# A change to a kernel

A Trainium2 kernel in raw Bass for eight cores. Each change is traced through the code before it is run; then its result is given, and at the end why.

## The inputs

From the reference program:

~~~python
kernel_name = 'mk_seq_postln_d1_jaxref_2048_572356'
def setup_inputs(seed: int = 0):
    np.random.seed(seed)
    _w = jnp.asarray
    def _L0_attn_setup():
        import jax, jax.numpy as jnp
        import numpy as np
        D_MODEL = 2048
        NHEAD = 16
        LN_EPS = 1e-05
        key = jax.random.key(seed)
        ks = jax.random.split(key, 6)
        scale = 1.0 / np.sqrt(D_MODEL)
        return {'x': jax.random.normal(ks[0], (4, 4096, D_MODEL), dtype=jnp.float32), 'Wq': jax.random.normal(ks[1], (D_MODEL, D_MODEL), dtype=jnp.float32) * scale, 'Wv': jax.random.normal(ks[2], (D_MODEL, D_MODEL), dtype=jnp.float32) * scale, 'Wg': jax.random.normal(ks[3], (D_MODEL, D_MODEL), dtype=jnp.float32) * scale, 'Wo': jax.random.normal(ks[4], (D_MODEL, D_MODEL), dtype=jnp.float32) * scale, 'beta': jnp.full((NHEAD,), -0.2, dtype=jnp.float32), 'ln_g': jnp.ones((D_MODEL,), dtype=jnp.float32), 'ln_b': jnp.zeros((D_MODEL,), dtype=jnp.float32)}
    _L0_attn_in = _L0_attn_setup()
    def _L0_ffn_setup():
        import jax, jax.numpy as jnp
        import numpy as np
        HIDDEN = 2048
        INTER = 8192
        BATCH, LOCAL_SEQ = (2, 4096)
        key = jax.random.key(seed)
        k1, k2, k3 = jax.random.split(key, 3)
        h_shard = jax.random.normal(k1, (BATCH, LOCAL_SEQ, HIDDEN), dtype=jnp.float32)
        w_gate_up = jax.random.normal(k2, (2 * INTER, HIDDEN), dtype=jnp.float32) * 0.02
        w_down = jax.random.normal(k3, (HIDDEN, INTER), dtype=jnp.float32) * 0.02
        return {'h_shard': h_shard, 'w_gate_up': w_gate_up, 'w_down': w_down}
    _L0_ffn_in = _L0_ffn_setup()
    _d = {
        "L0_attn_x": _L0_attn_in["x"],
        "L0_attn_Wq": _L0_attn_in["Wq"],
        "L0_attn_Wv": _L0_attn_in["Wv"],
        "L0_attn_Wg": _L0_attn_in["Wg"],
        "L0_attn_Wo": _L0_attn_in["Wo"],
        "L0_attn_beta": _L0_attn_in["beta"],
        "L0_attn_ln_g": _L0_attn_in["ln_g"],
        "L0_attn_ln_b": _L0_attn_in["ln_b"],
        "L0_ffn_w_gate_up": _L0_ffn_in["w_gate_up"],
        "L0_ffn_w_down": _L0_ffn_in["w_down"],
    }
    _x0 = _d["L0_attn_x"]
    _d["L0_attn_x"] = jax.random.normal(jax.random.fold_in(jax.random.key(seed), 1), (4, 2048, 2048), dtype=_x0.dtype)
    del _x0
    return _d
~~~

## The kernel

This version passes the check below.

~~~python
import contextlib
import numpy as np
import concourse.bass as bass
import concourse.mybir as mybir
from concourse.bass_utils import run_bass_kernel_spmd
F32 = mybir.dt.float32
BF16 = mybir.dt.bfloat16
AF = mybir.ActivationFunctionType
ALU = mybir.AluOpType
AX = mybir.AxisListType
AP = bass.AP
D = 2048
TOK = 1024
INTER = 8192
H = 16
KT = D // 128
NCH = TOK // 128
NT = 512
NPAIR = INTER // 128
WP = 8
NW = NPAIR // WP
EPS = 1e-5
NWARM = 14
NPAN = 3 * KT - 12
RING = 8
GURING = 4
KB = 1024
BLOCKS = [(0, 2), (2, 7), (7, 16)]
SIDE0 = [[], [(2, 3), (3, 5), (5, 7)], [(7, 9), (9, 11), (11, 13), (13, 15), (15, 16)]]
PANELS = [4, 2, 1]
def sum_count(b, side, g):
    return g // 2 + 1 + 4 * side if b == 0 else 12 + 24 * (b - 1) + 8 * side + g + 1
def bank_of(g):
    return g % 6
def panel_slot(i):
    return i % RING
def panel_count(i):
    return i // RING + 1
def unit_of(u):
    return (u % 4, u // 4) if u < 8 else (u // 2, u % 2)
def pair_done(j):
    return 4 + j + 1 if j < 4 else 2 * j + 2
def last_pieces(ci):
    whole = [(n * 512, 512, n) for n in range(4)]
    return whole if ci < NCH - 1 else whole[:3] + [(1536, 256, 3), (1792, 256, 3)]
ROW_CUTS = (0, 640, 1216, D)
def build_program():
    nc = bass.Bass("TRN2", target_bir_lowering=False)
    dram = lambda n, sh: nc.dram_tensor(n, sh, F32, kind="ExternalInput").ap()
    x_t = dram("x_t", [128, KT * TOK])
    x_loc = dram("x_loc", [TOK, D])
    x_car = dram("x_car", [TOK, D])
    cflag = dram("cflag", [1, 1])
    wq0 = dram("wq0", [128, KT * 512])
    wq12 = dram("wq12", [128, 2 * KT * 512])
    wpan = dram("wpan", [NPAN * 128, KT * 128])
    wo = dram("wo", [128, KT * D])
    wgu = dram("wgu", [NPAIR * 128, 2 * KT * 128])
    wd = dram("wd", [NW * 4 * 128, WP * 512])
    beta16 = dram("beta16", [1, H])
    lng_col = dram("lng_col", [128, KT])
    lnb_col = dram("lnb_col", [128, KT])
    out_loc = nc.dram_tensor("out_loc", [TOK, D], F32, kind="ExternalOutput").ap()
    es = contextlib.ExitStack()
    sem = lambda n: es.enter_context(nc.semaphore(n))
    small = lambda n, sh, dt: es.enter_context(nc.sbuf_tensor(n, sh, dt))
    arena = small("arena", [128, 192 * KB // 4], F32)
    base = nc.sbuf_base - 192 * KB
    RA, RB, RC, RD = base, base + 32 * KB, base + 64 * KB, base + 128 * KB
    at = lambda n, sh, dt, off: nc.alloc_sbuf_tensor_at(n, sh, dt, offset=off)
    act = at("act", [128, NCH * D], BF16, RA)
    x_f = at("x_f", [128, 2 * TOK], F32, RA)
    w_f = at("w_f", [128, 2 * 512], F32, RA + 8 * KB)
    xT = at("xT", [128, KT * TOK], BF16, RB)
    gu = at("gu", [128, GURING * 2 * D], BF16, RB)
    wo_s = at("wo_s", [128, KT * D], BF16, RC)
    xcar = at("xcar", [128, NCH * D], BF16, RC + 32 * KB)
    hbuf = at("hbuf", [128, 2 * WP * TOK], BF16, RC)
    wd_s = at("wd_s", [128, 4 * WP * 512], BF16, RC + 32 * KB)
    ring = at("ring", [128, RING * KT * 128], BF16, RD)
    part = [at("part01", [128, 16 * NT], F32, RD + 32 * KB), at("part2", [128, 8 * NT], F32, RC)]
    ring2 = at("ring2", [128, KT * 512], BF16, RC + 16 * KB)
    gate = at("gate", [128, 8 * TOK], BF16, RD + 32 * KB)
    st = at("st", [128, TOK], F32, RD + 48 * KB)
    sq = at("sq", [128, TOK], F32, RD + 52 * KB)
    s1 = at("s1", [128, TOK], F32, RD + 56 * KB)
    s2 = at("s2", [128, TOK], F32, RD + 60 * KB)
    acc = at("acc", [128, NCH * D], F32, RD)
    atmp = small("atmp", [128, 2 * TOK], F32)
    abase = nc.sbuf_base - 8 * KB
    xb = at("xb", [128, 2 * D], BF16, abase)
    xsq = at("xsq", [128, 256], F32, abase)
    sil = small("sil", [128, 2 * NT], F32)
    warm = at("warm", [128, NT], BF16, nc.sbuf_base - 4 * KB)
    wr = at("wr", [128, 128], F32, nc.sbuf_base - 4 * KB)
    junk = at("junk", [128, 2 * NT], F32, nc.sbuf_base - 4 * KB)
    ones = small("ones", [128, 128], F32)
    lng = small("lng", [128, KT], F32)
    lnb = small("lnb", [128, KT], F32)
    lam = small("lam", [128, H], F32)
    ll = small("ll", [128, H], F32)
    cfl = small("cfl", [128, 1], F32)
    rcol = small("rcol", [128, NCH], F32)
    wred = small("wred", [128, NCH * H], BF16)
    x0s = small("x0s", [128, KT], BF16)
    ecol = small("ecol", [128, H * KT], BF16)
    epsc = small("epsc", [128, 1], F32)
    bns = small("bns", [128, 2 * 24], F32)
    mv = small("mv", [128, 2 * 2], F32)
    rn = small("rn", [128, 2 * 2], F32)
    fs = small("fs", [128, 2 * 16], F32)
    fm = small("fm", [128, 2 * 2], F32)
    fv = small("fv", [128, 2], F32)
    fe = small("fe", [128, 2], F32)
    fr = small("fr", [128, 2 * 2], F32)
    P = [es.enter_context(nc.psum_tensor(f"p{i}", [128, 512], F32)) for i in range(8)]
    def act_k(k, n2=None):
        if n2 is None:
            return AP(act, k * 128, [[NCH * D, 128], [D, NCH], [1, 128]])
        return AP(act, n2 * 4 * D + k * 128, [[NCH * D, 128], [D, 4], [1, 128]])
    def as_chunks(t, width, off, n):
        return AP(t, off, [[width, 128], [128, n], [1, 128]])
    d_small = sem("d_small")
    d_h = [sem(f"d_h{k}") for k in range(2)]
    d_st = [[sem(f"d_st{b}_{i}") for i in range(len(p))] for b, p in enumerate(SIDE0)]
    d_ws = [[[sem(f"d_w{b}_{e}_{i}") for i in range(4 // PANELS[b])] for e in (1, 2)] for b in range(3)]
    d_ring = [sem(f"d_ring{i}") for i in range(RING)]
    d_car, d_wo = sem("d_car"), sem("d_wo")
    d_xr = [sem(f"d_xr{i}") for i in range(NCH)]
    d_tr = [sem(f"d_tr{i}") for i in range(NCH)]
    d_gu = [sem(f"d_gu{i}") for i in range(GURING)]
    d_wd = [sem(f"d_wd{i}") for i in range(5)]
    d_out = sem("d_out")
    s_st, s_grp, s_z, s_lst, s_wo = sem("s_st"), sem("s_grp"), sem("s_z"), sem("s_lst"), sem("s_wo")
    s_gate, s_up, s_dn = sem("s_gate"), sem("s_up"), sem("s_dn")
    s_iota, s_fsc = sem("s_iota"), sem("s_fsc")
    s_castw, s_pact, s_table = sem("s_castw"), sem("s_pact"), sem("s_table")
    s_lam, s_ll, s_wexp, s_qev, s_col = sem("s_lam"), sem("s_ll"), sem("s_wexp"), sem("s_qev"), sem("s_col")
    s_sq, s_mu, s_std, s_aff, s_gsil = sem("s_sq"), sem("s_mu"), sem("s_std"), sem("s_aff"), sem("s_gsil")
    s_std2, s_xb, s_fsil = sem("s_std2"), sem("s_xb"), sem("s_fsil")
    s_fsq, s_fstd, s_on2 = sem("s_fsq"), sem("s_fstd"), sem("s_on2")
    s_warm, s_castx, s_pdve = sem("s_warm"), sem("s_cast"), sem("s_pdve")
    s_x0, s_wmul, s_wred, s_e, s_scan = sem("s_x0"), sem("s_wmul"), sem("s_wred"), sem("s_e"), sem("s_scan")
    s_y, s_s1, s_s2, s_msq, s_var = sem("s_y"), sem("s_s1"), sem("s_s2"), sem("s_msq"), sem("s_var")
    s_rstd, s_ln1, s_ar, s_a, s_y2 = sem("s_rstd"), sem("s_ln1"), sem("s_ar"), sem("s_a"), sem("s_y2")
    s_wev, s_bn, s_mv, s_rs2, s_nm2 = sem("s_wev"), sem("s_bn"), sem("s_mv"), sem("s_rs2"), sem("s_nm2")
    s_accn, s_fh, s_dacc = sem("s_accn"), sem("s_fh"), sem("s_dacc")
    s_fsum, s_fmean, s_fvar, s_fsq5 = sem("s_fsum"), sem("s_fmean"), sem("s_fvar"), sem("s_fsq5")
    s_frs, s_fnm, s_on1 = sem("s_frs"), sem("s_fnm"), sem("s_on1")
    def part_of(side, g):
        t = part[side // 2]
        return t, (8 if side == 2 else 16) * NT, (8 * (side % 2) + g) * NT
    blk = es.enter_context(nc.Block())
    @blk.sync
    def _(sy):
        for k in range(2):
            sy.dma_start(x_f[:, k * TOK:(k + 1) * TOK], x_t[:, k * TOK:(k + 1) * TOK]).then_inc(d_h[k], 16)
        sy.wait_ge(s_st, 64)
        sy.dma_start(lam[:, :], AP(beta16.tensor, 0, [[0, 128], [1, H]])).then_inc(d_small, 16)
        sy.dma_start(cfl[:, :], AP(cflag.tensor, 0, [[0, 128], [1, 1]])).then_inc(d_small, 16)
        sy.dma_start(lng[:, :], lng_col).then_inc(d_small, 16)
        sy.dma_start(lnb[:, :], lnb_col).then_inc(d_small, 16)
        for ci in (2, 3, 0, 1, 4, 5, 6, 7):
            if ci < 4:
                sy.wait_ge(s_grp, {2: 60, 3: 64, 0: 68, 1: 72}[ci])
            elif ci == 4:
                sy.wait_ge(s_y2, 12)
            elif ci == 5:
                sy.wait_ge(s_y2, 16)
            sy.dma_start(acc[:, ci * D:(ci + 1) * D],
                         x_loc[ci * 128:(ci + 1) * 128, :]).then_inc(d_xr[ci], 16)
        for c in range(NCH):
            sy.wait_ge(s_wo, 4 * (c + 1))
            sy.wait_ge(s_xb, c + 1)
            sy.dma_start_transpose(AP(act, c * D, [[NCH * D, 128], [128, KT], [1, 128]]),
                                   xb[:, (c % 2) * D:(c % 2 + 1) * D]).then_inc(d_tr[c], 16)
        for ci in range(NCH):
            for e in range(2):
                sy.wait_ge(s_on1, 2 * ci + e + 1)
                sy.dma_start(out_loc[ci * 128:(ci + 1) * 128, ROW_CUTS[e]:ROW_CUTS[e + 1]],
                             acc[:, ci * D + ROW_CUTS[e]:ci * D + ROW_CUTS[e + 1]]).then_inc(d_out, 16)
        sy.wait_ge(d_out, 16 * 3 * NCH)
    @blk.gpsimd
    def _(g):
        def startup(b, i):
            k0, k1 = SIDE0[b][i]
            g.dma_start(xT[:, k0 * TOK:k1 * TOK], x_t[:, k0 * TOK:k1 * TOK]).then_inc(d_st[b][i], 16)
            g.dma_start(ring[:, k0 * 512:k1 * 512], wq0[:, k0 * 512:k1 * 512]).then_inc(d_st[b][i], 16)
        def other_side(b, side, i):
            k0, k1 = BLOCKS[b]
            n = PANELS[b] * (k1 - k0) * 128
            o = k0 * 512 + i * n
            dst = ring[:, KT * 512 + o:KT * 512 + o + n] if side == 1 else ring2[:, o:o + n]
            src = wq12[:, (side - 1) * KT * 512 + o:(side - 1) * KT * 512 + o + n]
            g.dma_start(dst, src).then_inc(d_ws[b][side - 1][i], 16)
        def panel(i):
            s = panel_slot(i)
            if i >= 8:
                g.wait_ge(s_grp, 2 * (i - 8) + 2)
            else:
                g.wait_ge(s_st, 56 if i < 4 else 64)
            g.dma_start(ring[:, s * D:(s + 1) * D],
                        wpan[i * 128:(i + 1) * 128, :]).then_inc(d_ring[s], 16)
        def carry(c):
            g.dma_start(xcar[:, c * D:(c + 1) * D],
                        x_car[c * 128:(c + 1) * 128, :]).then_inc(d_car, 16)
        for b in range(3):
            for i in range(len(SIDE0[b])):
                startup(b, i)
            for side in (1, 2):
                for i in range(4 // PANELS[b]):
                    other_side(b, side, i)
            if b == 0:
                g.iota(rcol[:, :], [[-128, NCH]], base=TOK - 1, channel_multiplier=-1,
                       allow_small_or_imprecise_dtypes=True)
                g.memset(epsc[:, :], EPS).then_inc(s_iota, 1)
        g.memset(fs[:, :], 0.0).then_inc(s_fsc, 1)
        g.wait_ge(s_fsc, 1)
        for m in range(2):
            g.memset(fs[:, m * 16 + 15:m * 16 + 16], EPS * D * D).then_inc(s_fsc, 1)
        g.memset(ones[:, :], 1.0).then_inc(s_iota, 1)
        for i in range(4):
            panel(i)
        for c in range(4):
            carry(c)
        panel(4)
        for c in range(4, NCH):
            carry(c)
        for i in range(5, NPAN):
            panel(i)
            if i % 2 == 1:
                k = (i - 5) // 2
                if k == 0:
                    g.wait_ge(s_pdve, sum_count(2, 2, 7))
                if k == 8:
                    g.wait_ge(s_z, 1)
                g.dma_start(wo_s[:, k * D:(k + 1) * D], wo[:, k * D:(k + 1) * D]).then_inc(d_wo, 16)
        g.wait_ge(s_grp, 72)
        for j in range(NPAIR):
            if j >= GURING:
                g.wait_ge(s_up, pair_done(j - GURING))
            g.dma_start(gu[:, (j % GURING) * 2 * D:(j % GURING + 1) * 2 * D],
                        wgu[j * 128:(j + 1) * 128, :]).then_inc(d_gu[j % GURING], 16)
            if j >= WP and j % 2 == 0:
                si = (j - WP) // 2
                if si == 0:
                    g.wait_ge(s_wo, 32)
                if si >= 4:
                    g.wait_ge(s_dn, 8 * (si - 4) + 8)
                g.dma_start(wd_s[:, (si % 4) * WP * 512:(si % 4 + 1) * WP * 512],
                            wd[si * 128:(si + 1) * 128, :]).then_inc(d_wd[si % 4], 16)
        for n in (0, 1, 3, 2):
            si = 4 * (NW - 1) + n
            if n < 3:
                g.wait_ge(s_dn, 8 * (si - 4) + 8)
                g.dma_start(wd_s[:, n * WP * 512:(n + 1) * WP * 512],
                            wd[si * 128:(si + 1) * 128, :]).then_inc(d_wd[n], 16)
            else:
                g.wait_ge(s_up, pair_done(60))
                g.dma_start(gu[:, 0:WP * 512],
                            wd[si * 128:(si + 1) * 128, :]).then_inc(d_wd[4], 16)
    @blk.tensor
    def _(t):
        t.wait_ge(s_warm, 1)
        for _ in range(NWARM):
            t.matmul(P[7][:, :], warm[:, 0:128], warm[:, :], start=True, stop=True)
        def startup_mm(b, side, g, k):
            p, n2 = g // 2, g % 2
            k0, k1 = BLOCKS[b]
            if side == 0:
                w = ring[:, k * 512 + p * 128:k * 512 + (p + 1) * 128]
            else:
                o = k0 * 512 + (p * (k1 - k0) + k - k0) * 128
                w = ring[:, KT * 512 + o:KT * 512 + o + 128] if side == 1 else ring2[:, o:o + 128]
            return t.matmul(P[g][:, :], w, xT[:, k * TOK + n2 * NT:k * TOK + (n2 + 1) * NT],
                            start=(k == k0), stop=(k == k1 - 1))
        def startup_bank(b, side, g):
            if side == 0 and b == 0:
                return
            b0, side0 = (b, side - 1) if side else (b - 1, 2)
            if b0 == 0 and g % 2:
                t.wait_ge(s_pact, g // 2 + 1 + 4 * side0)
            else:
                t.wait_ge(s_pdve, sum_count(b0, side0, g))
        for b in range(3):
            for k in range(*BLOCKS[b]):
                if b == 0:
                    t.wait_ge(s_castw, k + 1)
                    t.wait_ge(s_castx, 2 * k + 1)
                for i, (k0, k1) in enumerate(SIDE0[b]):
                    if k == k0:
                        t.wait_ge(d_st[b][i], 32)
                for g in ([0, 2, 4, 6, 1, 3, 5, 7] if k == 0 else range(8)):
                    if b == 0 and g == 1:
                        t.wait_ge(s_castx, 2 * k + 2)
                    if k == BLOCKS[b][0]:
                        startup_bank(b, 0, g)
                    mm = startup_mm(b, 0, g, k)
                    if k == BLOCKS[b][1] - 1:
                        mm.then_inc(s_st, 1)
            for side in (1, 2):
                for g in range(8):
                    if g % (2 * PANELS[b]) == 0:
                        t.wait_ge(d_ws[b][side - 1][g // (2 * PANELS[b])], 16)
                    startup_bank(b, side, g)
                    for k in range(*BLOCKS[b]):
                        mm = startup_mm(b, side, g, k)
                    mm.then_inc(s_st, 1)
        def panel_group(i, g, n2):
            s = panel_slot(i)
            for k in range(KT):
                mm = t.matmul(P[bank_of(g)][:, :],
                              ring[:, s * D + k * 128:s * D + (k + 1) * 128],
                              xT[:, k * TOK + n2 * NT:k * TOK + (n2 + 1) * NT],
                              start=(k == 0), stop=(k == KT - 1))
            mm.then_inc(s_grp, 1)
        def bank_free(g):
            old = g - 6
            if old < 0:
                t.wait_ge(s_pdve, sum_count(2, 2, g))
            elif old < 8:
                t.wait_ge(s_qev, old + 1)
            elif old < 40:
                t.wait_ge(s_scan, 2 * ((old - 8) // 2) + (2 if old % 2 == 0 else 1))
            else:
                t.wait_ge(s_gsil, old - 40 + 1)
        for i in range(4):
            t.wait_ge(d_ring[panel_slot(i)], 16 * panel_count(i))
            for n2 in range(2):
                g = 2 * i + n2
                bank_free(g)
                panel_group(i, g, n2)
        t.wait_ge(d_car, 16 * NCH)
        t.wait_ge(s_wred, 1)
        t.wait_ge(s_pdve, sum_count(2, 2, 6))
        for dt in range(KT):
            for c in range(NCH):
                mm = t.matmul(P[6][:, dt * H:(dt + 1) * H],
                              xcar[:, c * D + dt * 128:c * D + (dt + 1) * 128],
                              wred[:, c * H:(c + 1) * H],
                              start=(c == 0), stop=(c == NCH - 1))
        mm.then_inc(s_z, 1)
        for h in range(H):
            i = 4 + h
            t.wait_ge(d_ring[panel_slot(i)], 16 * panel_count(i))
            for e in range(2):
                g = 8 + 2 * h + e
                bank_free(g)
                if e == 1:
                    t.wait_ge(s_col, h + 1)
                panel_group(i, g, 1 - e)
        for dt in range(KT):
            i = 20 + dt
            t.wait_ge(d_ring[panel_slot(i)], 16 * panel_count(i))
            for e in range(2):
                g = 40 + 2 * dt + e
                bank_free(g)
                if dt == 0 and e == 1:
                    t.wait_ge(s_col, H + 1)
                panel_group(i, g, 1 - e)
            if dt in (1, 2):
                f = dt - 1
                if f == 0:
                    t.wait_ge(s_iota, 2)
                    t.wait_ge(s_pdve, sum_count(2, 2, 7))
                    t.wait_ge(s_e, H)
                    t.wait_ge(s_s1, H)
                    t.wait_ge(s_s2, H - 1)
                else:
                    t.wait_ge(s_mu, 1)
                    t.wait_ge(s_var, 1)
                t.matmul(P[6][:, :], ones[:, :], s1[:, f * NT:(f + 1) * NT], start=True, stop=True)
                t.matmul(P[7][:, :], ones[:, :], s2[:, f * NT:(f + 1) * NT],
                         start=True, stop=True).then_inc(s_lst, 1)
        def wo_mm(ci, n, k):
            return t.matmul(P[(4 * ci + n) % 8][:, :],
                            act[:, ci * D + k * 128:ci * D + (k + 1) * 128],
                            wo_s[:, k * D + n * 512:k * D + (n + 1) * 512],
                            start=(k == 0), stop=(k == KT - 1))
        t.wait_ge(d_wo, 16 * KT)
        for n in range(4):
            t.wait_ge(s_gsil, [27, 28, 29, 30][n])
            for k in range(KT - 1):
                t.wait_ge(s_y2, k + 1)
                wo_mm(0, n, k)
        t.wait_ge(s_y2, KT)
        for n in range(4):
            wo_mm(0, n, KT - 1).then_inc(s_wo, 1)
        for ci in range(1, NCH):
            for n in range(4):
                idx = 4 * ci + n
                if idx >= 8:
                    t.wait_ge(s_wev, idx - 7)
                elif idx == 6:
                    t.wait_ge(s_mu, 2)
                    t.wait_ge(s_var, 2)
                for k in range(KT):
                    mm = wo_mm(ci, n, k)
                mm.then_inc(s_wo, 1)
        def unit(u):
            j, n2 = unit_of(u)
            off = (j % GURING) * 2 * D
            gb, ub = P[u % 2], P[2 + u % 2]
            t.wait_ge(d_gu[j % GURING], 16 * (j // GURING + 1))
            if u == 0 or u == 4:
                for c in range(u, u + 4):
                    t.wait_ge(d_tr[c], 16)
            if u < 2:
                t.wait_ge(s_wev, 25 + u)
            else:
                t.wait_ge(s_fsil, u - 1)
            for k in range(KT):
                mm = t.matmul(gb[:, :], gu[:, off + k * 128:off + (k + 1) * 128],
                              AP(act, n2 * 4 * D + k * 128, [[NCH * D, 128], [D, 4], [1, 128]]),
                              start=(k == 0), stop=(k == KT - 1))
            mm.then_inc(s_gate, 1)
            if u < 2:
                t.wait_ge(s_wev, 27 + u)
            else:
                t.wait_ge(s_fh, u - 1)
            for k in range(KT):
                mm = t.matmul(ub[:, :], gu[:, off + D + k * 128:off + D + (k + 1) * 128],
                              AP(act, n2 * 4 * D + k * 128, [[NCH * D, 128], [D, 4], [1, 128]]),
                              start=(k == 0), stop=(k == KT - 1))
            mm.then_inc(s_up, 1)
        def down_mm(w, q, ci, kk, rhs):
            hoff = (w % 2) * WP * TOK + kk * TOK + ci * 128
            return t.matmul(P[4 + q % 4][:, :], hbuf[:, hoff:hoff + 128], rhs,
                            start=(kk == 0), stop=(kk == WP - 1))
        for w in range(NW):
            for jj in range(WP):
                for e in range(2):
                    u = 2 * (w * WP + jj) + e
                    unit(u)
                if w == 0:
                    continue
                for pc in range(4 * jj, 4 * jj + 4):
                    n, ci = pc // 8, pc % 8
                    q = 32 * (w - 1) + pc
                    si = 4 * (w - 1) + n
                    if pc == 0:
                        t.wait_ge(s_fh, 16 * w)
                    if ci == 0:
                        t.wait_ge(d_wd[n], 16 * (si // 4 + 1))
                    if q < 4:
                        t.wait_ge(s_wev, 32)
                    else:
                        t.wait_ge(s_dacc, q - 3)
                    for kk in range(WP):
                        off = n * WP * 512 + kk * 512
                        mm = down_mm(w - 1, q, ci, kk, wd_s[:, off:off + 512])
                    mm.then_inc(s_dn, 1)
        w = NW - 1
        def last_rhs(n, kk, c0, cw):
            if n == 3:
                return gu[:, kk * 512 + c0 % 512:kk * 512 + c0 % 512 + cw]
            return wd_s[:, n * WP * 512 + kk * 512:n * WP * 512 + (kk + 1) * 512]
        for ci in range(NCH):
            for pi, (c0, cw, n) in enumerate(last_pieces(ci)):
                q = 32 * w + 4 * ci + pi
                if ci == 0:
                    t.wait_ge(d_wd[4 if n == 3 else n], 16 if n == 3 else 16 * NW)
                if q == 32 * w:
                    t.wait_ge(s_fh, 16 * NW)
                t.wait_ge(s_dacc, q - 3)
                for kk in range(WP):
                    hoff = (w % 2) * WP * TOK + kk * TOK + ci * 128
                    mm = t.matmul(P[4 + q % 4][:, 0:cw], hbuf[:, hoff:hoff + 128],
                                  last_rhs(n, kk, c0, cw), start=(kk == 0), stop=(kk == WP - 1))
                mm.then_inc(s_dn, 1)
    @blk.scalar
    def _(sc):
        for k in range(2):
            sc.dma_start(w_f[:, k * 512:(k + 1) * 512], wq0[:, k * 512:(k + 1) * 512]).then_inc(d_h[k], 16)
        sc.wait_ge(s_warm, 1)
        sc.activation(junk[:, 512:513], warm[:, 0:1], AF.Copy).then_inc(s_table, 1)
        for k in range(2):
            sc.wait_ge(d_h[k], 32)
            sc.activation(ring[:, k * 512:(k + 1) * 512], w_f[:, k * 512:(k + 1) * 512],
                          AF.Copy).then_inc(s_castw, 1)
        for side in range(3):
            for g in range(1, 8, 2):
                sc.wait_ge(s_st, 8 * side + g + 1)
                pt, _, off = part_of(side, g)
                sc.activation(pt[:, off:off + NT], P[g][:, :], AF.Copy).then_inc(s_pact, 1)
        sc.wait_ge(d_small, 64)
        sc.activation(lam[:, :], lam[:, :], AF.Sigmoid).then_inc(s_lam, 1)
        sc.wait_ge(s_lam, 1)
        sc.activation(ll[:, :], lam[:, :], AF.Ln).then_inc(s_ll, 1)
        for g in range(8):
            if g == 2:
                sc.wait_ge(s_wmul, 1)
                sc.activation(wr[:, :], wr[:, :], AF.Exp).then_inc(s_wexp, 1)
            dt, n2 = 12 + g // 2, g % 2
            sc.wait_ge(s_grp, g + 1)
            sc.activation(act_k(dt, n2), as_chunks(P[bank_of(g)], 512, 0, 4), AF.Copy).then_inc(s_qev, 1)
        def column(h):
            if h == 0:
                sc.wait_ge(s_grp, 7)
            else:
                sc.wait_ge(s_grp, 8 + 2 * h)
            if h < H:
                sc.wait_ge(s_e, h + 1)
            col = AP(xT, 0, [[KT * TOK, 128], [TOK, KT]])
            src = ecol[:, h * KT:(h + 1) * KT] if h < H else x0s[:, :]
            sc.activation(col, src, AF.Copy).then_inc(s_col, 1)
        def square(h):
            sc.wait_ge(s_y, h + 1)
            if h >= 2:
                sc.wait_ge(s_s2, h - 1)
            dst = s2 if h == 0 else sq
            sc.activation(as_chunks(dst, TOK, 0, NCH), act_k(h), AF.Square).then_inc(s_sq, 1)
        for h in range(H):
            column(h)
            if h >= 2:
                square(h - 2)
        square(H - 2)
        column(H)
        square(H - 1)
        def silu(dt):
            for e in range(2):
                gi, n2 = 2 * dt + e, 1 - e
                if dt >= 8:
                    sc.wait_ge(s_y2, dt - 7)
                sc.wait_ge(s_grp, 40 + gi + 1)
                off = (dt % 8) * TOK + n2 * NT
                sc.activation(gate[:, off:off + NT], P[bank_of(40 + gi)][:, :],
                              AF.Silu).then_inc(s_gsil, 1)
        def mean_and_std(f):
            sl = slice(f * NT, (f + 1) * NT)
            sc.wait_ge(s_lst, f + 1)
            sc.activation(s1[:, sl], P[6][:, :], AF.Copy, scale=1.0 / D).then_inc(s_mu, 1)
            sc.wait_ge(s_var, f + 1)
            sc.activation(s2[:, sl], s2[:, sl], AF.Sqrt, bias=epsc[:, 0:1]).then_inc(s_std, 1)
        def affine(k):
            sc.wait_ge(s_a, k + 1)
            if k >= 2:
                sc.wait_ge(s_y2, k - 1)
            dst = st if k % 2 == 0 else sq
            sc.activation(dst[:, :], atmp[:, (k % 2) * TOK:(k % 2 + 1) * TOK], AF.Identity,
                          scale=lng[:, k:k + 1], bias=lnb[:, k:k + 1]).then_inc(s_aff, 1)
        sc.wait_ge(s_iota, 1)
        silu(0)
        silu(1)
        mean_and_std(0)
        silu(2)
        mean_and_std(1)
        silu(3)
        for dt in range(4, KT):
            for k in ([2 * dt - 8, 2 * dt - 7] if dt < 8 else [dt]):
                affine(k)
            silu(dt)
        def ln2(c):
            m = (c % 2) * 2
            sc.wait_ge(s_mv, c + 1)
            sc.activation(rn[:, m:m + 1], mv[:, m + 1:m + 2], AF.Sqrt,
                          bias=epsc[:, 0:1]).then_inc(s_std2, 1)
            sc.wait_ge(s_nm2, c + 1)
            if c >= 2:
                sc.wait_ge(d_tr[c - 2], 16)
            sc.activation(xb[:, (c % 2) * D:(c % 2 + 1) * D], acc[:, c * D:(c + 1) * D], AF.Identity,
                          scale=rn[:, m:m + 1], bias=rn[:, m + 1:m + 2]).then_inc(s_xb, 1)
        def ffn_silu(u):
            sc.wait_ge(s_gate, u + 1)
            if u >= 2:
                sc.wait_ge(s_fh, u - 1)
            sc.activation(sil[:, (u % 2) * NT:(u % 2 + 1) * NT], P[u % 2][:, :],
                          AF.Silu).then_inc(s_fsil, 1)
        for c in range(NCH):
            ln2(c)
        for u in range(2 * NPAIR):
            ffn_silu(u)
        sc.wait_ge(s_fsc, 3)
        for ci in range(NCH):
            m = ci % 2
            for n, (c0, cw, _) in enumerate(last_pieces(ci)[:4]):
                q = 32 * (NW - 1) + 4 * ci + n
                sc.wait_ge(s_dacc, q + 1)
                if ci >= 2:
                    sc.wait_ge(s_fsum, ci - 1)
                if 4 * ci + n >= 2:
                    sc.wait_ge(s_fsq, 4 * ci + n - 1)
                sc.activation(junk[:, (n % 2) * NT:(n % 2) * NT + cw],
                              acc[:, ci * D + c0:ci * D + c0 + cw], AF.Square, scale=float(D) ** 0.5,
                              accum_out=fs[:, m * 16 + 8 + n:m * 16 + 9 + n]).then_inc(s_fsq, 1)
            sc.wait_ge(s_fvar, ci + 1)
            sc.activation(fr[:, 2 * m:2 * m + 1], fv[:, m:m + 1], AF.Sqrt,
                          scale=-1.0 / (D * D)).then_inc(s_fstd, 1)
            sc.wait_ge(s_fnm, ci + 1)
            sl = slice(ci * D + ROW_CUTS[2], (ci + 1) * D)
            sc.activation(acc[:, sl], acc[:, sl], AF.Identity, scale=fr[:, 2 * m:2 * m + 1],
                          bias=fr[:, 2 * m + 1:2 * m + 2]).then_inc(s_on2, 1)
            sc.wait_ge(s_on2, ci + 1)
            sc.dma_start(out_loc[ci * 128:(ci + 1) * 128, ROW_CUTS[2]:D], acc[:, sl]).then_inc(d_out, 16)
    @blk.vector
    def _(v):
        v.memset(warm[:, :], 0.0).then_inc(s_warm, 1)
        for k in range(2):
            v.wait_ge(d_h[k], 32)
            for n2 in range(2):
                o = k * TOK + n2 * NT
                v.tensor_copy(xT[:, o:o + NT], x_f[:, o:o + NT]).then_inc(s_castx, 1)
        for side in range(3):
            for g in range(0, 8, 2):
                v.wait_ge(s_st, 8 * side + g + 1)
                pt, _, off = part_of(side, g)
                v.tensor_copy(pt[:, off:off + NT], P[g][:, :]).then_inc(s_pdve, 1)
        for b in range(1, 3):
            for side in range(3):
                for g in range(8):
                    pt, width, off = part_of(side, g)
                    v.wait_ge(s_st, 24 * b + 8 * side + g + 1)
                    if b == 1:
                        if g % 2:
                            v.wait_ge(s_pact, 4 * side + g // 2 + 1)
                        else:
                            v.wait_ge(s_pdve, sum_count(0, side, g))
                        v.tensor_add(pt[:, off:off + NT], P[g][:, :],
                                     pt[:, off:off + NT]).then_inc(s_pdve, 1)
                    else:
                        v.wait_ge(s_pdve, sum_count(1, side, g))
                        v.tensor_add(act_k(4 * side + g // 2, g % 2), as_chunks(P[g], NT, 0, 4),
                                     as_chunks(pt, width, off, 4)).then_inc(s_pdve, 1)
        v.wait_ge(s_ll, 1)
        v.wait_ge(s_iota, 1)
        for c in range(NCH):
            op = v.tensor_scalar_mul(wr[:, c * H:(c + 1) * H], ll[:, :], rcol[:, c:c + 1])
        op.then_inc(s_wmul, 1)
        v.wait_ge(s_wexp, 1)
        v.tensor_scalar_mul(wred[:, :], wr[:, :], cfl[:, 0:1]).then_inc(s_wred, 1)
        for d in d_st:
            for piece in d:
                v.wait_ge(piece, 32)
        v.wait_ge(s_castx, 4)
        v.tensor_copy(x0s[:, :], AP(xT, 0, [[KT * TOK, 128], [TOK, KT]])).then_inc(s_x0, 1)
        v.wait_ge(s_x0, 1)
        v.wait_ge(s_z, 1)
        for h in range(H):
            v.scalar_tensor_tensor(ecol[:, h * KT:(h + 1) * KT],
                                   AP(P[6], h, [[512, 128], [H, KT]]), lam[:, h:h + 1],
                                   x0s[:, :], ALU.mult, ALU.add).then_inc(s_e, 1)
        v.wait_ge(s_qev, 8)
        v.wait_ge(s_pdve, sum_count(2, 2, 7))
        for h in range(H):
            decay = AP(lam, h, [[H, 128], [0, NT]])
            v.wait_ge(s_grp, 8 + 2 * h + 2)
            if h:
                v.wait_ge(s_y, h)
            v.tensor_tensor_scan(st[:, 0:NT], decay, P[bank_of(8 + 2 * h + 1)][:, :], 0.0,
                                 ALU.mult, ALU.add).then_inc(s_scan, 1)
            v.wait_ge(s_scan, 2 * h + 1)
            v.tensor_tensor_scan(st[:, NT:TOK], decay, P[bank_of(8 + 2 * h)][:, :],
                                 st[:, NT - 1:NT], ALU.mult, ALU.add).then_inc(s_scan, 1)
            v.wait_ge(s_scan, 2 * h + 2)
            v.tensor_mul(act_k(h), act_k(h), as_chunks(st, TOK, 0, NCH)).then_inc(s_y, 1)
            v.wait_ge(s_y, h + 1)
            if h == 0:
                v.tensor_copy(as_chunks(s1, TOK, 0, NCH), act_k(h)).then_inc(s_s1, 1)
            else:
                v.wait_ge(s_s1, h)
                v.tensor_add(as_chunks(s1, TOK, 0, NCH), as_chunks(s1, TOK, 0, NCH),
                             act_k(h)).then_inc(s_s1, 1)
            if h >= 2:
                v.wait_ge(s_sq, h)
                if h >= 3:
                    v.wait_ge(s_s2, h - 2)
                v.tensor_add(s2[:, :], s2[:, :], sq[:, :]).then_inc(s_s2, 1)
        v.wait_ge(s_sq, H)
        v.wait_ge(s_s2, H - 2)
        v.tensor_add(s2[:, :], s2[:, :], sq[:, :]).then_inc(s_s2, 1)
        for f in range(2):
            sl = slice(f * NT, (f + 1) * NT)
            v.wait_ge(s_mu, f + 1)
            v.tensor_mul(st[:, sl], s1[:, sl], s1[:, sl]).then_inc(s_msq, 1)
            v.wait_ge(s_msq, f + 1)
            v.scalar_tensor_tensor(s2[:, sl], P[7][:, :], 1.0 / D, st[:, sl],
                                   ALU.mult, ALU.subtract).then_inc(s_var, 1)
            v.wait_ge(s_std, f + 1)
            v.reciprocal(s2[:, sl], s2[:, sl]).then_inc(s_rstd, 1)
            v.wait_ge(s_rstd, f + 1)
            v.scalar_tensor_tensor(s1[:, sl], s1[:, sl], -1.0, s2[:, sl],
                                   ALU.mult, ALU.mult).then_inc(s_ln1, 1)
        v.wait_ge(s_ln1, 2)
        def normalise(k):
            if k >= 2:
                v.wait_ge(s_aff, k - 1)
            a = as_chunks(atmp, 2 * TOK, (k % 2) * TOK, NCH)
            v.tensor_mul(a, act_k(k), as_chunks(s2, TOK, 0, NCH)).then_inc(s_ar, 1)
            v.wait_ge(s_ar, k + 1)
            v.tensor_add(a, a, as_chunks(s1, TOK, 0, NCH)).then_inc(s_a, 1)
        normalise(0)
        for k in range(KT):
            if k + 1 < KT:
                normalise(k + 1)
            v.wait_ge(s_aff, k + 1)
            v.wait_ge(s_gsil, 2 * k + 2)
            src = st if k % 2 == 0 else sq
            v.tensor_mul(act_k(k), as_chunks(src, TOK, 0, NCH),
                         as_chunks(gate, 8 * TOK, (k % 8) * TOK, NCH)).then_inc(s_y2, 1)
        for ci in range(NCH):
            m = ci % 2
            v.wait_ge(d_xr[ci], 16)
            for n in range(4):
                idx = 4 * ci + n
                sl = acc[:, ci * D + n * 512:ci * D + (n + 1) * 512]
                v.wait_ge(s_wo, idx + 1)
                v.tensor_add(sl, P[idx % 8][:, :], sl).then_inc(s_wev, 1)
                v.wait_ge(s_wev, idx + 1)
                v.bn_stats(bns[:, m * 24 + n * 6:m * 24 + n * 6 + 6], sl).then_inc(s_bn, 1)
            v.wait_ge(s_bn, 4 * ci + 4)
            if ci >= 2:
                v.wait_ge(s_std2, ci - 1)
            v.bn_aggr(mv[:, 2 * m:2 * m + 2], bns[:, m * 24:m * 24 + 24]).then_inc(s_mv, 1)
            v.wait_ge(s_std2, ci + 1)
            v.reciprocal(rn[:, 2 * m:2 * m + 1], rn[:, 2 * m:2 * m + 1]).then_inc(s_rs2, 1)
            v.wait_ge(s_rs2, ci + 1)
            v.scalar_tensor_tensor(rn[:, 2 * m + 1:2 * m + 2], mv[:, 2 * m:2 * m + 1], -1.0,
                                   rn[:, 2 * m:2 * m + 1], ALU.mult, ALU.mult).then_inc(s_nm2, 1)
            v.wait_ge(s_xb, ci + 1)
            v.wait_ge(s_nm2, ci + 1)
            v.tensor_scalar(acc[:, ci * D:(ci + 1) * D], acc[:, ci * D:(ci + 1) * D],
                            rn[:, 2 * m:2 * m + 1], rn[:, 2 * m + 1:2 * m + 2],
                            ALU.mult, ALU.add).then_inc(s_accn, 1)
        def down_sum(q, old, ci, n):
            sl = acc[:, ci * D + n * 512:ci * D + (n + 1) * 512]
            v.wait_ge(s_dn, q + 1)
            if q < 32:
                v.wait_ge(s_accn, NCH)
            else:
                v.wait_ge(s_dacc, old + 1)
            v.tensor_add(sl, sl, P[4 + q % 4][:, :]).then_inc(s_dacc, 1)
        for w in range(NW):
            for jj in range(WP):
                for e in range(2):
                    u = 2 * (w * WP + jj) + e
                    j, n2 = unit_of(u)
                    if w >= 2 and jj == 0 and e == 0:
                        v.wait_ge(s_dn, 32 * (w - 1))
                    if u == 0:
                        v.wait_ge(s_wo, 32)
                    v.wait_ge(s_up, u + 1)
                    v.wait_ge(s_fsil, u + 1)
                    off = (w % 2) * WP * TOK + (j % WP) * TOK + n2 * NT
                    v.tensor_mul(hbuf[:, off:off + NT], sil[:, (u % 2) * NT:(u % 2 + 1) * NT],
                                 P[2 + u % 2][:, :]).then_inc(s_fh, 1)
                if w == 0:
                    continue
                for pc in range(4 * jj, 4 * jj + 4):
                    q = 32 * (w - 1) + pc
                    down_sum(q, q - 32, pc % 8, pc // 8)
        v.wait_ge(s_fsc, 3)
        for ci in range(NCH):
            m = ci % 2
            pieces = last_pieces(ci)
            for pi, (c0, cw, n) in enumerate(pieces):
                q = 32 * (NW - 1) + 4 * ci + pi
                if ci >= 2:
                    v.wait_ge(s_fsum, ci - 1)
                sl = acc[:, ci * D + c0:ci * D + c0 + cw]
                v.wait_ge(s_dn, q + 1)
                v.wait_ge(s_dacc, 32 * (NW - 2) + 8 * n + ci + 1)
                v.scalar_tensor_tensor(sl, P[4 + q % 4][:, 0:cw], 1.0, sl, ALU.mult, ALU.add,
                                       accum_out=fs[:, m * 16 + pi:m * 16 + pi + 1]).then_inc(s_dacc, 1)
            v.wait_ge(s_dacc, 32 * (NW - 1) + 4 * ci + len(pieces))
            if len(pieces) > 4:
                v.scalar_tensor_tensor(xsq[:, 0:cw], sl, float(D), sl, ALU.mult, ALU.mult,
                                       accum_out=fs[:, m * 16 + 12:m * 16 + 13]).then_inc(s_fsq5, 1)
                v.wait_ge(s_fsq5, 1)
            v.wait_ge(s_fsq, 4 * ci + 4)
            v.tensor_reduce(fm[:, 2 * m:2 * m + 2], AP(fs, m * 16, [[32, 128], [8, 2], [1, 8]]),
                            AX.X, ALU.add).then_inc(s_fsum, 1)
            v.wait_ge(s_fsum, ci + 1)
            v.scalar_tensor_tensor(fv[:, m:m + 1], fm[:, 2 * m:2 * m + 1], fm[:, 2 * m:2 * m + 1],
                                   fm[:, 2 * m + 1:2 * m + 2], ALU.mult, ALU.subtract).then_inc(s_fvar, 1)
            v.tensor_scalar_mul(fe[:, m:m + 1], fm[:, 2 * m:2 * m + 1], 1.0 / D).then_inc(s_fmean, 1)
            v.wait_ge(s_fstd, ci + 1)
            v.reciprocal(fr[:, 2 * m:2 * m + 1], fr[:, 2 * m:2 * m + 1]).then_inc(s_frs, 1)
            v.wait_ge(s_frs, ci + 1)
            v.wait_ge(s_fmean, ci + 1)
            v.scalar_tensor_tensor(fr[:, 2 * m + 1:2 * m + 2], fe[:, m:m + 1], -1.0,
                                   fr[:, 2 * m:2 * m + 1], ALU.mult, ALU.mult).then_inc(s_fnm, 1)
            for e in range(2):
                sl = acc[:, ci * D + ROW_CUTS[e]:ci * D + ROW_CUTS[e + 1]]
                v.tensor_scalar(sl, sl, fe[:, m:m + 1], fr[:, 2 * m:2 * m + 1],
                                ALU.subtract, ALU.mult).then_inc(s_on1, 1)
    es.close()
    return nc
_NC_CACHE = {}
def _get_nc():
    if "nc" not in _NC_CACHE:
        _NC_CACHE["nc"] = build_program()
    return _NC_CACHE["nc"]
def _panels(w, width):
    K, N = w.shape
    return w.reshape(K // 128, 128, N // width, width).transpose(2, 1, 0, 3).reshape(
        (N // width) * 128, (K // 128) * width)
def make_in_maps(x, wq, wv, wg, wo, wgu_t, wd_t, beta, lng, lnb):
    wq0 = np.ascontiguousarray(_panels(wq[:, 0:512], 512))
    wq12 = np.empty((128, 2, KT * 512), dtype=np.float32)
    for e in range(2):
        side = wq[:, 512 * (e + 1):512 * (e + 2)].reshape(KT, 128, 4, 128)
        for k0, k1 in BLOCKS:
            wq12[:, e, k0 * 512:k1 * 512] = side[k0:k1].transpose(1, 2, 0, 3).reshape(128, -1)
    wq12 = wq12.reshape(128, 2 * KT * 512)
    wpan = np.ascontiguousarray(np.concatenate(
        [_panels(wq[:, 1536:], 128), _panels(wv, 128), _panels(wg, 128)], axis=0))
    wo_p = np.ascontiguousarray(wo.reshape(KT, 128, D).transpose(1, 0, 2).reshape(128, KT * D))
    gate_p = _panels(wgu_t[:, 0:INTER], 128)
    up_p = _panels(wgu_t[:, INTER:], 128)
    wgu = np.ascontiguousarray(np.concatenate([gate_p, up_p], axis=1))
    wd = np.ascontiguousarray(
        wd_t.reshape(NW, WP, 128, 4, 512).transpose(0, 3, 2, 1, 4).reshape(NW * 4 * 128, WP * 512))
    in_maps = []
    for core in range(8):
        b, half = core // 2, core % 2
        xl = np.ascontiguousarray(x[b, half * TOK:(half + 1) * TOK])
        in_maps.append({
            "x_loc": xl,
            "x_t": np.ascontiguousarray(xl.reshape(TOK, KT, 128).transpose(2, 1, 0).reshape(128, KT * TOK)),
            "x_car": np.ascontiguousarray(x[b, 0:TOK]),
            "cflag": np.array([[1.0 if half == 1 else 0.0]], dtype=np.float32),
            "wq0": wq0, "wq12": wq12, "wpan": wpan, "wo": wo_p, "wgu": wgu, "wd": wd,
            "beta16": beta, "lng_col": lng, "lnb_col": lnb,
        })
    return in_maps
def kernel(L0_attn_x, L0_attn_Wq, L0_attn_Wv, L0_attn_Wg, L0_attn_Wo,
           L0_attn_beta, L0_attn_ln_g, L0_attn_ln_b,
           L0_ffn_w_gate_up, L0_ffn_w_down):
    B, S, _ = L0_attn_x.shape
    f32 = lambda a: np.ascontiguousarray(np.asarray(a, dtype=np.float32))
    x = f32(L0_attn_x)
    in_maps = make_in_maps(
        x, f32(L0_attn_Wq), f32(L0_attn_Wv), f32(L0_attn_Wg), f32(L0_attn_Wo),
        f32(np.asarray(L0_ffn_w_gate_up).T), f32(np.asarray(L0_ffn_w_down).T),
        f32(L0_attn_beta).reshape(1, H),
        f32(f32(L0_attn_ln_g).reshape(KT, 128).T), f32(f32(L0_attn_ln_b).reshape(KT, 128).T))
    res = run_bass_kernel_spmd(_get_nc(), in_maps, core_ids=list(range(8)))
    out = np.empty((B, S, D), dtype=np.float32)
    for core in range(8):
        b, half = core // 2, core % 2
        out[b, half * TOK:(half + 1) * TOK] = res.results[core]["out_loc"]
    return out
~~~

## The check

Each version is built for the chip and then run in the instruction-level simulator with its race detector on. The run must end, and the outputs must be finite and agree with the reference within bounds. A version can fail by a data race, a semaphore race, a deadlock, NaN or inf, wrong values, a read of memory that it has not written, or a refusal by the build. The simulator fills memory that was never written with NaN and refuses most reads of bytes that still belong to an earlier tile.

## Change 1, to the kernel above

~~~diff
--- before.py
+++ after.py
@@ -20,13 +20,13 @@
 WP = 8
 NW = NPAIR // WP
 EPS = 1e-5
-NWARM = 14
+NWARM = 12
 NPAN = 3 * KT - 12
 RING = 8
 GURING = 4
 KB = 1024
-BLOCKS = [(0, 2), (2, 7), (7, 16)]
-SIDE0 = [[], [(2, 3), (3, 5), (5, 7)], [(7, 9), (9, 11), (11, 13), (13, 15), (15, 16)]]
+BLOCKS = [(0, 2), (2, 6), (6, 16)]
+SIDE0 = [[], [(2, 3), (3, 4), (4, 6)], [(6, 8), (8, 10), (10, 12), (12, 14), (14, 16)]]
 PANELS = [4, 2, 1]
 def sum_count(b, side, g):
     return g // 2 + 1 + 4 * side if b == 0 else 12 + 24 * (b - 1) + 8 * side + g + 1
@@ -121,7 +121,8 @@
     def as_chunks(t, width, off, n):
         return AP(t, off, [[width, 128], [128, n], [1, 128]])
     d_small = sem("d_small")
-    d_h = [sem(f"d_h{k}") for k in range(2)]
+    d_hx = [sem(f"d_hx{i}") for i in range(4)]
+    d_hw = [sem(f"d_hw{k}") for k in range(2)]
     d_st = [[sem(f"d_st{b}_{i}") for i in range(len(p))] for b, p in enumerate(SIDE0)]
     d_ws = [[[sem(f"d_w{b}_{e}_{i}") for i in range(4 // PANELS[b])] for e in (1, 2)] for b in range(3)]
     d_ring = [sem(f"d_ring{i}") for i in range(RING)]
@@ -153,8 +154,8 @@
     blk = es.enter_context(nc.Block())
     @blk.sync
     def _(sy):
-        for k in range(2):
-            sy.dma_start(x_f[:, k * TOK:(k + 1) * TOK], x_t[:, k * TOK:(k + 1) * TOK]).then_inc(d_h[k], 16)
+        for i in range(4):
+            sy.dma_start(x_f[:, i * NT:(i + 1) * NT], x_t[:, i * NT:(i + 1) * NT]).then_inc(d_hx[i], 16)
         sy.wait_ge(s_st, 64)
         sy.dma_start(lam[:, :], AP(beta16.tensor, 0, [[0, 128], [1, H]])).then_inc(d_small, 16)
         sy.dma_start(cfl[:, :], AP(cflag.tensor, 0, [[0, 128], [1, 1]])).then_inc(d_small, 16)
@@ -204,21 +205,20 @@
         def carry(c):
             g.dma_start(xcar[:, c * D:(c + 1) * D],
                         x_car[c * 128:(c + 1) * 128, :]).then_inc(d_car, 16)
+        g.iota(rcol[:, :], [[-128, NCH]], base=TOK - 1, channel_multiplier=-1,
+               allow_small_or_imprecise_dtypes=True)
+        g.memset(epsc[:, :], EPS).then_inc(s_iota, 1)
+        g.memset(fs[:, :], 0.0).then_inc(s_fsc, 1)
+        g.wait_ge(s_fsc, 1)
+        for m in range(2):
+            g.memset(fs[:, m * 16 + 15:m * 16 + 16], EPS * D * D).then_inc(s_fsc, 1)
+        g.memset(ones[:, :], 1.0).then_inc(s_iota, 1)
         for b in range(3):
             for i in range(len(SIDE0[b])):
                 startup(b, i)
             for side in (1, 2):
                 for i in range(4 // PANELS[b]):
                     other_side(b, side, i)
-            if b == 0:
-                g.iota(rcol[:, :], [[-128, NCH]], base=TOK - 1, channel_multiplier=-1,
-                       allow_small_or_imprecise_dtypes=True)
-                g.memset(epsc[:, :], EPS).then_inc(s_iota, 1)
-        g.memset(fs[:, :], 0.0).then_inc(s_fsc, 1)
-        g.wait_ge(s_fsc, 1)
-        for m in range(2):
-            g.memset(fs[:, m * 16 + 15:m * 16 + 16], EPS * D * D).then_inc(s_fsc, 1)
-        g.memset(ones[:, :], 1.0).then_inc(s_iota, 1)
         for i in range(4):
             panel(i)
         for c in range(4):
@@ -290,7 +290,7 @@
                 for i, (k0, k1) in enumerate(SIDE0[b]):
                     if k == k0:
                         t.wait_ge(d_st[b][i], 32)
-                for g in ([0, 2, 4, 6, 1, 3, 5, 7] if k == 0 else range(8)):
+                for g in ([0, 2, 4, 6, 1, 3, 5, 7] if b == 0 else range(8)):
                     if b == 0 and g == 1:
                         t.wait_ge(s_castx, 2 * k + 2)
                     if k == BLOCKS[b][0]:
@@ -471,11 +471,11 @@
     @blk.scalar
     def _(sc):
         for k in range(2):
-            sc.dma_start(w_f[:, k * 512:(k + 1) * 512], wq0[:, k * 512:(k + 1) * 512]).then_inc(d_h[k], 16)
+            sc.dma_start(w_f[:, k * 512:(k + 1) * 512], wq0[:, k * 512:(k + 1) * 512]).then_inc(d_hw[k], 16)
         sc.wait_ge(s_warm, 1)
         sc.activation(junk[:, 512:513], warm[:, 0:1], AF.Copy).then_inc(s_table, 1)
         for k in range(2):
-            sc.wait_ge(d_h[k], 32)
+            sc.wait_ge(d_hw[k], 16)
             sc.activation(ring[:, k * 512:(k + 1) * 512], w_f[:, k * 512:(k + 1) * 512],
                           AF.Copy).then_inc(s_castw, 1)
         for side in range(3):
@@ -595,11 +595,9 @@
     @blk.vector
     def _(v):
         v.memset(warm[:, :], 0.0).then_inc(s_warm, 1)
-        for k in range(2):
-            v.wait_ge(d_h[k], 32)
-            for n2 in range(2):
-                o = k * TOK + n2 * NT
-                v.tensor_copy(xT[:, o:o + NT], x_f[:, o:o + NT]).then_inc(s_castx, 1)
+        for i in range(4):
+            v.wait_ge(d_hx[i], 16)
+            v.tensor_copy(xT[:, i * NT:(i + 1) * NT], x_f[:, i * NT:(i + 1) * NT]).then_inc(s_castx, 1)
         for side in range(3):
             for g in range(0, 8, 2):
                 v.wait_ge(s_st, 8 * side + g + 1)
~~~

### Trace

1. Hunks in order.
- Constants: `NWARM` 14 to 12; `BLOCKS` becomes (0,2),(2,6),(6,16); `SIDE0` is re-cut. Touches `ring`, `ring2`, `xT`, `d_st`, `d_ws`, the host packing of `wq12`.
- Semaphores: `d_h[2]` becomes `d_hx[4]` and `d_hw[2]`.
- Sync queue: the head of `x_t` goes into `x_f` in four DMAs of 512 columns.
- GpSimd: `iota` and the memsets of `epsc`, `fs`, `ones` move ahead of the DMAs.
- TensorE: the order `[0, 2, 4, 6, 1, 3, 5, 7]` now applies for `b == 0`, not only `k == 0`. Touches P[0..7] and `s_st`.
- ScalarE: waits `d_hw[k]` at 16.
- VectorE: four copies `x_f` to `xT`, each after its own `d_hx[i]`.

2. Warm-up. Twelve matmuls into P[7] instead of fourteen, all with `start=True`. The first real matmul into P[7] has k == k0 and so `start=True` as well. Nothing counts the warm-ups, so this is timing only.

3. Block cuts. Do the pieces of `SIDE0` cover the blocks? Block 1: 2-3, 3-4, 4-6. Block 2: 6-8, 8-10, 10-12, 12-14, 14-16. All k from 2 to 15 appear once, and each start k0 meets `if k == k0: t.wait_ge(d_st[b][i], 32)`, two DMAs of 16. Piece counts stay 3 and 5, and the semaphores are sized by `len(p)`.
For the other sides, `n = PANELS[b] * (k1 - k0) * 128`: block 1 gives 2·4·128 = 1024, two pieces, from o = 1024 to 3072 = 6·512. Block 2 gives 1·10·128 = 1280, four pieces, 3072 to 8192. The matmul offset for b = 2, p = 3, k = 15 is 3072 + (30+9)·128 = 8064, ending at 8192, inside `KT * 512`. The host loop `for k0, k1 in BLOCKS` packs p-major over k within the block, the same layout. Closed by those expressions.

4. Do counts on `s_st` depend on the cuts? Each block adds 8 per side, one per bank, whatever its length: 24 per block, 72 in all. `panel` waits 56 for slots 0-3 (elements 0 to 8192 of `ring`, side 0) and 64 for slots 4-7 (side 1). The side 0 group of block 2 ends at 48 + 8 = 56. The totals hold.

5. Head loads. `x_f` has 2·1024 columns; four DMAs of 512 fill 0 to 2048 exactly. Each has its own semaphore, as the Trainium skill's DMA page advises for in-flight transfers, and 16 is the full count. `d_hw[k]` gets only the weight DMA, so 16 is right. Vector copy i fills xT columns i·512, and `s_castx` reaches i + 1. For k = 0 the halves are counts 1 and 2; for k = 1, counts 3 and 4. The remaining use `v.wait_ge(s_castx, 4)` still holds. No printed line still names `d_h`.

6. Moved GpSimd work. `rcol`, `epsc`, `fs`, `ones` are separate `small` tensors with no earlier writer. `s_iota` still goes 1 (after `epsc`) then 2 (after `ones`); the reader of `ones` waits 2, the reader of `rcol` waits 1. `iota` has no increment of its own, and the same-queue `epsc` memset follows it as before. `s_fsc` is waited at 1 between the memset and the two column writes, then 3 by the others. Nothing new is opened.

7. Matmul order, operand side. With b = 0 and k = 1 the order is now even banks first. Even g reads `xT` with n2 = 0, needing castx 3, obtained by `t.wait_ge(s_castx, 2 * k + 1)`. At g == 1 the wait is for 4, before the first odd bank. Operands are covered.

8. Matmul order, completion side. Which pass raises `s_st`? `if k == BLOCKS[b][1] - 1: mm.then_inc(s_st, 1)`, so for block 0 it is k = 1. Before the change that pass ran `range(8)` and the nth increment belonged to bank n - 1. Now the increments come in this order: 1 from P[0], 2 from P[2], 3 from P[4], 4 from P[6], 5 from P[1], 6 from P[3], 7 from P[5], 8 from P[7].

9. Readers on VectorE: `v.wait_ge(s_st, 8 * side + g + 1)` for side 0 and g = 0, 2, 4, 6, that is 1, 3, 5, 7. At 1, P[0] is done. At 3, P[2] is done. At 5, P[4] is done. At 7, P[6] is done. The even readers are all late enough.

10. Readers on ScalarE: `for g in range(1, 8, 2): sc.wait_ge(s_st, 8 * side + g + 1)`.
- g = 1 waits 2: only P[0] and P[2] have finished. P[1] finishes at 5.
- g = 3 waits 4: P[0], P[2], P[4], P[6]. P[3] finishes at 6.
- g = 5 waits 6: P[1] and P[3] are added, P[5] is not; it finishes at 7.
- g = 7 waits 8: all done.
So `sc.activation(pt[:, off:off + NT], P[g][:, :], AF.Copy)` for g = 1 may start while TensorE still has P[4], P[6] and then the k = 1 matmul on P[1] to run.

11. Could another wait order the copy behind P[1]? Before this copy ScalarE waits `s_warm`, `d_hw[0]`, `d_hw[1]`, and its own casts. None depends on the k = 1 matmul of P[1]. In the other direction, TensorE waits `s_castx` 4 before P[1], an increment from VectorE, not from ScalarE's copy; `startup_bank(0, 0, g)` returns at once. TensorE waits on `s_pact` only before side 1 rewrites the bank. The read and the write of P[1] are therefore ordered in neither direction; P[3] and P[5] have the same gap.

12. What would be read? The k = 0 pass finished over every bank before k = 1 began, and matmuls complete in program order according to the Trainium skill's TensorE page, so P[1] holds finite k = 0 sums. NaN is not indicated. On a chip an early read would lose the k = 1 contribution in `part01`, giving wrong values as a consequence. A read overlapping the write is also the case the skill's PSUM page describes as a bank collision.

13. Does anything get stuck? All counts still reach their totals, and `s_pact` still advances, so no deadlock shows. Sides 1 and 2, and blocks 1 and 2, run g in natural order, so their counts match their banks.

14. Weighing: the cuts, split loads and moved memsets hold. The reordered last pass of block 0 detaches the `s_st` count from the bank number for odd banks, leaving ScalarE's reads of P[1], P[3] and P[5] unordered with TensorE's accumulating writes. That missing order is present whatever the timing, and comes at ScalarE's first evacuation of the run; on a chip wrong values could follow from it later. The forecast is a data race on PSUM.

Verdict before the run: it fails with a data race (chance of passing: 3 in 100).

### Result

The version failed with a data race.

~~~text
PsumBankConflict: PSUM bank conflict (core 0): Activation READ(p1) and the earlier PE WRITE(p1) both use PSUM bank 1, partitions 0-31, and nothing orders them: the earlier instruction is PE instruction #25 and engine Activation is only synchronized with PE instructions through #22.
Prior Instruction I-506 :  PE Matmult out=[dt.float32@p1_set:[[512, 128], [1, 512]]] in=[dt.bfloat16@xT_46_set+1536:[[16384, 128], [1, 512]], dt.bfloat16@ring_52_set+512:[[16384, 128], [1, 128]]] start_tensor_calc=False stop_tensor_calc=True tile_size=(128, 128) tile_position=(0, 0)  update:S[s_st]++1
Current Instruction I-9839 : ACT Activation out=[dt.float32@part01_53_set+512:[[8192, 128], [1, 512]]] in=[dt.float32@p1_set:[[512, 128], [1, 512]], 0, 1, 0] func=ActivationFunctionType.Copy  update:S[s_pact]++1
~~~

## Trying a fix

Step 10 found this fault. PE instruction #25 is the k = 1 matmul on p1 and gives increment 5 of s_st; Activation waits for 2, which covers only #22, P[2]. The side 0 waits on odd banks must become 5, 6, 7, 8; the new matmul order can stay.

~~~diff
--- before.py
+++ after.py
@@ -481,5 +481,5 @@
         for side in range(3):
             for g in range(1, 8, 2):
-                sc.wait_ge(s_st, 8 * side + g + 1)
+                sc.wait_ge(s_st, 8 * side + g + 1 if side else 5 + g // 2)
                 pt, _, off = part_of(side, g)
                 sc.activation(pt[:, off:off + NT], P[g][:, :], AF.Copy).then_inc(s_pact, 1)
~~~

For side 0, g = 1, 3, 5, 7 now wait for 5, 6, 7, 8, the increments of P[1], P[3], P[5], P[7]. VectorE's waits 1, 3, 5, 7 already cover the even banks. TensorE issues all of side 0 without waiting for an evacuation, so the higher counts cannot close a cycle. Sides 1 and 2 keep natural order. The main remaining risk is a fault in the new cuts or split loads that this one hid; their counts and offsets agree. Chance of passing: 94 in 100.

The patched version passed the check.

The pass confirms that ScalarE's side 0 waits were the fault and that the new cuts, split loads, moved memsets and reordered pass stand with it in the simulator; the patched version was not run on a chip. The patch cures the fault and gives up no part of the change. VectorE's side 0 waits of 3, 5 and 7 are safe as they stand, though later than P[2], P[4] and P[6] need, which finish at 2, 3 and 4.

## Why change 1 failed

The deciding rule, that a count proves only the increments made so far, comes from the code: the pass that carries `mm.then_inc(s_st, 1)` sets which bank each count stands for. Before the change the k = 1 pass of block 0 ran `range(8)`, so count g + 1 meant bank g. A chip could be harmed too: the skill's PSUM page says the hardware does not arbitrate such a collision, and an early read would miss the k = 1 term (not run).

The trace in hindsight. Steps 8 and 10 decided it: step 8 listed which bank raises each count, and step 10 set that list against ScalarE's waits. Recounted, step 11 is wrong in two details that leave its conclusion standing: ScalarE has no wait on its own casts, which only precede the copy in its queue, and `startup_bank` waits on `s_pact` for the odd banks before side 2 and before block 1 as well as before side 1. The result settles whether anything else orders the copy behind P[1]: nothing does, and the pair is the first that step 10 named. The patched version keeps the cuts, split loads and moved memsets, so its pass agrees with steps 3 to 6 in the simulator.

To carry over. When a change reorders a loop whose iterations raise one shared counting semaphore, list which iteration gives each count and recheck every wait on that semaphore that relies on a count standing for a particular iteration.
